# A change to a kernel

A Trainium2 kernel in raw Bass. Each change is traced through the code before it is run; then its result is given, and at the end why.

## The inputs

From the reference program:

~~~python
kernel_name = 'mk_seq_preln_d1_jaxref_r4_8678d0'
_drawn_inputs = setup_inputs
def setup_inputs(seed: int=0):
    np.random.seed(seed)
    _w = jnp.asarray
    def _L0_attn_setup():
        import math
        import jax, jax.numpy as jnp
        import numpy as np
        N_HEADS = 8
        EPS = 1e-05
        key = jax.random.key(seed)
        ks = jax.random.split(key, 5)
        B, L, D = (4, 512, 256)
        w_scale = 0.02
        return {'x': jax.random.normal(ks[0], (B, L, D), dtype=jnp.float32), 'Wq': jax.random.normal(ks[1], (D, D), dtype=jnp.float32) * w_scale, 'Wk': jax.random.normal(ks[2], (D, D), dtype=jnp.float32) * w_scale, 'Wv': jax.random.normal(ks[3], (D, D), dtype=jnp.float32) * w_scale, 'Wo': jax.random.normal(ks[4], (D, D), dtype=jnp.float32) * w_scale, 'gn_weight': jnp.ones((D,), dtype=jnp.float32), 'gn_bias': jnp.zeros((D,), dtype=jnp.float32)}
    _L0_attn_in = _L0_attn_setup()
    def _L0_ffn_setup():
        import jax, jax.numpy as jnp
        import numpy as np
        MAX_VAL = 100.0
        key = jax.random.key(seed)
        k1, k2, k3 = jax.random.split(key, 3)
        B, S, D_IN, D_OUT = (4, 2048, 256, 256)
        x = jax.random.normal(k1, (B, S, D_IN), dtype=jnp.float32)
        weights = jax.random.normal(k2, (D_OUT, D_IN), dtype=jnp.float32)
        scale = jnp.ones((D_OUT,), dtype=jnp.float32)
        bias = jax.random.normal(k3, (D_OUT,), dtype=jnp.float32)
        return {'x': x, 'weights': weights, 'scale': scale, 'bias': bias}
    _L0_ffn_in = _L0_ffn_setup()
    _d = {'L0_attn_x': _L0_attn_in['x'], 'L0_attn_Wq': _L0_attn_in['Wq'], 'L0_attn_Wk': _L0_attn_in['Wk'], 'L0_attn_Wv': _L0_attn_in['Wv'], 'L0_attn_Wo': _L0_attn_in['Wo'], 'L0_attn_gn_weight': _L0_attn_in['gn_weight'], 'L0_attn_gn_bias': _L0_attn_in['gn_bias'], 'L0_ffn_weights': _L0_ffn_in['weights'], 'L0_ffn_scale': _L0_ffn_in['scale'], 'L0_ffn_bias': _L0_ffn_in['bias']}
    _x0 = _d['L0_attn_x']
    _d['L0_attn_x'] = jax.random.normal(jax.random.fold_in(jax.random.key(seed), 1), (8, 512, 256), dtype=_x0.dtype)
    del _x0
    return _d
def setup_inputs(seed=0):
    import zlib
    import numpy as np
    out = dict(_drawn_inputs(seed))
    spreads = {'L0_attn_gn_weight': (1.0, 0.2),
     'L0_attn_gn_bias': (0.0, 0.298),
     'L0_ffn_scale': (1.0, 0.2)}
    factors = {}
    for name, (base, spread) in spreads.items():
        noise = np.random.default_rng([zlib.crc32(name.encode()), seed]).standard_normal(out[name].shape)
        drawn = base * np.exp(spread * noise) if base else spread * noise
        out[name] = jnp.asarray(drawn.astype(out[name].dtype))
    for name, factor in factors.items():
        out[name] = (out[name] * factor).astype(out[name].dtype)
    return out
~~~

## The kernel

This version passes the check below. Parts that the changes do not touch are left out, as marked.

~~~python
from contextlib import ExitStack
import numpy as np
import concourse.bass as bass
from concourse import mybir
F32 = mybir.dt.float32
F16 = mybir.dt.float16
ALU = mybir.AluOpType
ACT = mybir.ActivationFunctionType
P = 128
B = 8
L = 512
D = 256
H = 8
DH = D // H
KC = D // P
HG = P // DH
NT = L // P
EPS = 1e-5
MAX_VAL = 100.0
class Seq:
    def __init__(self, offset, turn=None):
        self.offset, self.turn = offset, turn
        self.parity = offset % 2
    def __add__(self, k):
        return Seq(self.offset + k, self.turn)
    def count(self, each, more=0):
        fixed = self.offset * each + more
        return fixed if self.turn is None else self.turn * (2 * each) + fixed
    def same_parity_count(self, each, more=0):
        fixed = self.offset // 2 * each + more
# ... lines 31 to 37 stand in the diff
    with ExitStack() as ctx:
        def sb(name, shape, dt=F32):
# ... lines 40 to 49 stand in the diff
        cols = sb("cols", [P, 4, KC])
        dq = sb("dq", [P, KC, L])
        dk = sb("dk", [P, KC, L])
        sq = sb("sq", [P, 4, P])
        ident, causal, same_head, head_avg = (sq[:, n, :] for n in range(4))
        neg_half = sb("neg_half", [P, NT])
        dve_gate, pool_gate = sb("dve_gate", [P, 1]), sb("pool_gate", [P, 1])
        xs = [sb(f"xs{p}", [P, NT, D]) for p in range(2)]
        st1 = sb("st1", [P, NT, 6])
        mv1 = sb("mv1", [P, NT, 2])
        nm1 = sb("nm1", [P, NT])
# ... lines 61 to 67 stand in the diff
        v = sb("v", [P, NT, D])
        probs = [sb(f"probs{p}", [P, HG, P]) for p in range(2)]
# ... lines 70 to 76 stand in the diff
        gve = sb("gve", [P, KC])
        grs = sb("grs", [P, KC])
        gscale = sb("gscale", [P, KC])
# ... lines 80 to 91 stand in the diff
        fT = sb("fT", [P, KC, L])
        clipped = sb("clipped", [P, NT, D])
        res = [sb(f"res{p}", [P, NT, D]) for p in range(2)]
        ps = ctx.enter_context(nc.psum_tensor("ps", [P, 8, 512], F32))
        Y, STATE, MISC = 4, 6, 7
# ... lines 97 to 103 stand in the diff
        state_ps = sem("state_ps")
        y_ps = sem("y_ps")
        xn2T_ps, ffn_ps, back_ps = sem("xn2T_ps"), sem("ffn_ps"), sem("back_ps")
        aggr1, ln1_st = sem("aggr1"), sem("ln1_st")
        q_sb, k_sb = sem("q_sb"), sem("k_sb")
        gn_st = sem("gn_st")
        x1_sb = sem("x1_sb")
# ... lines 111 to 126 stand in the diff
                odd = Seq(1, r)
                step(odd, True)
                step(odd + 1, True)
            step(Seq(B - 1), True, last=True)
            step(Seq(B), False, last=True)
        block = ctx.enter_context(nc.Block())
        @block.sync
        def _(sp):
            def load_x(s):
                if not s.is_(1):
                    sp.wait_ge(xn_ok, (s + -1).count(1))
# ... lines 138 to 151 stand in the diff
                    return
                prev = cur + -1
                if not last:
                    load_x(cur + 1)
                sp.wait_ge(res_ok, prev.count(1, 1 + FREE))
                sp.dma_start(out_v[prev.count(1)], res[prev.parity][:, :, :]).then_inc(stored[prev.parity], 16)
            steps(sp, step)
            for p in range(2):
                sp.wait_ge(stored[p], 16 * (B // 2) + FREE)
        @block.tensor
        def _(pe):
            def xn_transposes(s, kc):
                if kc == 0:
                    pe.wait_ge(xn_ok, s.count(1, 1))
# ... lines 166 to 192 stand in the diff
                    c = 2 * half + j
                    for g in range(KC):
                        mm = pe.transpose(ps[:, 2 + half, j * D + g * P:j * D + (g + 1) * P],
                                          kT[:, g, c * P:(c + 1) * P], ident)
                mm.then_inc(ktok_ps, 1)
            def scores(s, u):
                c, g = divmod(u, KC)
                for h in range(HG):
                    rows = slice(h * DH, (h + 1) * DH)
                    mm = pe.matmul(ps[:, h, 0:P], kT[rows, g, c * P:(c + 1) * P], qT[rows, g, c * P:(c + 1) * P],
                                   start=True, stop=True)
                mm.then_inc(scores_ps, 1)
            def update_state(s, c):
                if c == 0:
                    pe.wait_ge(v_sb, s.count(2, 2))
                else:
                    pe.wait_ge(state_sb, s.count(3, c))
                for g in range(KC):
                    mm = pe.matmul(ps[:, STATE, g * P:(g + 1) * P], ktok[:, c, g * P:(g + 1) * P],
                                   v[:, c, g * P:(g + 1) * P], start=(c == 0 and g == 0), stop=(c == NT - 2),
                                   skip_group_check=True)
                mm.then_inc(state_ps, 1)
            def outputs(s, u):
                c, g = divmod(u, KC)
                ys = ps[:, Y + g, c * P:(c + 1) * P]
# ... lines 218 to 221 left out
                              start=True, stop=False, skip_group_check=True)
                for h in range(HG):
# ... lines 224 to 234 stand in the diff
            def ffn(s, o):
                n = 0
                for part in (hi, lo):
                    for kc in range(KC):
                        mm = pe.matmul(ps[:, MISC, :], wsign[:, kc, o * P:(o + 1) * P], part[:, kc, :],
                                       start=(n == 0), stop=(n == 2 * KC - 1))
                        n += 1
                mm.then_inc(ffn_ps, 1)
            def back_transposes(s, half):
                for j in range(2):
                    t = 2 * half + j
                    for o in range(KC):
                        mm = pe.transpose(ps[:, MISC, j * D + o * P:j * D + (o + 1) * P],
                                          fT[:, o, t * P:(t + 1) * P], ident)
                mm.then_inc(back_ps, 1)
            def misc(n, cur, has_cur, last):
                prev = cur + -1
                has_prev = not (cur.is_(0))
                if n is None:
                    return
                if n < 2 and not last:
                    nxt = cur + 1
# ... lines 257 to 269 stand in the diff
                if n == 3:
                    pe.wait_ge(lo_sb, prev.count(2, 1))
                    xn2_transposes(prev, 1)
                if n == 4:
                    pe.wait_ge(lo_sb, prev.count(2, 2))
                    ffn(prev, 0)
                if n == 5:
                    pe.wait_ge(fT_sb, prev.count(2, 1))
                    ffn(prev, 1)
                if n == 6:
                    pe.wait_ge(fT_sb, prev.count(2, 2))
                    back_transposes(prev, 0)
# ... lines 282 to 312 stand in the diff
                    project_v(cur, 1)
                    pe.wait_ge(k_sb, cur.count(2, 2))
# ... lines 315 to 355 stand in the diff
            def ln_tile(j, src, st, aggr):
                dve.bn_stats(st[:, j, :], src[:, j, :]).then_inc(aggr, 1)
            def ln_sums(s, st, mv, nm, ve, aggr, done):
                dve.wait_ge(aggr, s.count(2 * NT, NT))
                dve.memset(dve_gate[:, :], 0.0)
                for j in range(NT):
                    dve.bn_aggr(mv[:, j, :], st[:, j, :]).then_inc(aggr, 1)
                dve.wait_ge(aggr, s.count(2 * NT, 2 * NT))
                dve.tensor_scalar(ve[:, :], mv[:, :, 1], EPS, None, ALU.add).then_inc(done, 1)
                dve.tensor_scalar(nm[:, :], mv[:, :, 0], -1.0, None, ALU.mult).then_inc(done, 1)
            def ln1(s):
                dve.wait_ge(x_in[s.parity], s.same_parity_count(16, 16))
                if not s.is_(0):
                    dve.wait_ge(xn_ok, s.count(1))
                for j in range(NT):
                    ln_tile(j, xs[s.parity], st1, aggr1)
                ln_sums(s, st1, mv1, nm1, ve1, aggr1, ln1_st)
            def ln2_tile(s, j):
# ... lines 374 to 420 stand in the diff
                                  causal.rearrange("p (a t) -> p a t", a=1).broadcast_to([P, HG, P]),
                                  ALU.mult).then_inc(masked, 1)
            def copy_state(s, c):
                dve.wait_ge(state_ps, s.count(3, c + 1))
# ... lines 425 to 430 stand in the diff
            def clip(s, half):
                dve.wait_ge(back_ps, s.count(2, half + 1))
                if half == 0 and not (s.is_(0)):
                    dve.wait_ge(res_ok, s.count(1, FREE))
                dve.tensor_scalar(clipped[:, 2 * half:2 * half + 2, :],
                                  ps[:, MISC, :].rearrange("p (j c) -> p j c", j=2),
                                  MAX_VAL, -MAX_VAL, ALU.min, ALU.max).then_inc(clip_sb, 1)
            def step(cur, has_cur, last=False):
                has_prev = not (cur.is_(0))
# ... lines 440 to 442 left out
                if has_cur:
                    decayed(cur, 0, 0, q_ps, dq, qT, q_sb)
                if has_prev:
                    gn_deviation(prev)
                if has_cur:
                    decayed(cur, 1, 0, q_ps, dq, qT, q_sb)
                if has_prev:
                    gn_variance(prev)
                    gn_affine(prev)
# ... lines 452 to 500 stand in the diff
                if has_cur:
                    act.wait_ge(x_in[cur.parity], cur.same_parity_count(16, 16))
                    if not (cur.is_(0) or cur.is_(1)):
                        act.wait_ge(res_ok, prev.count(1, FREE))
                    act.copy(x1[cur.parity][:, :, :], xs[cur.parity][:, :, :]).then_inc(x_copied, 1)
                if has_prev:
                    act.wait_ge(gn_st, prev.count(GN_STEPS, GN_STEPS))
                    for g in range(KC):
                        act.activation(yn[:, g, :], ps[:, Y + g, :], ACT.Identity, bias=gbias[:, g:g + 1],
                                       scale=gscale[:, g:g + 1]).then_inc(yn_sb, 1)
                if has_cur:
                    for half in range(2):
                        act.wait_ge(v_ps, cur.count(2, half + 1))
                        act.copy(v[:, 2 * half:2 * half + 2, :],
                                 ps[:, (MISC, STATE)[half], :].rearrange("p (j c) -> p j c", j=2)).then_inc(v_sb, 1)
                    for half in range(2):
                        act.wait_ge(ktok_ps, cur.count(2, half + 1))
                        act.copy(ktok[:, 2 * half:2 * half + 2, :],
# ... lines 519 to 526 stand in the diff
                    for o in range(KC):
                        act.wait_ge(ffn_ps, prev.count(2, o + 1))
# ... lines 529 to 535 stand in the diff
        def _(pool):
            pool.memset(neg_half[:, :], -0.5).then_inc(const_ok, 1)
# ... lines 538 to 572 stand in the diff
    ramp = np.linspace(start, stop, H).astype(np.float32)
    gamma = (np.float32(1.0) - np.exp(ramp)).astype(np.float64)
    power = np.arange(L) - L // 2
    by_head = gamma[:, None] ** power[None, :]
    decay_q = np.repeat(by_head, DH, axis=0).astype(np.float32)
    decay_k = np.repeat(1.0 / by_head, DH, axis=0).astype(np.float32)
    n = np.arange(P)
    same = (n[:, None] // DH) == (n[None, :] // DH)
    squares = np.stack([np.eye(P), n[:, None] <= n[None, :], same, same / DH]).astype(np.float32)
    return decay_q, decay_k, squares
def by_partition(vectors):
    return np.stack(vectors).reshape(len(vectors), KC, P).transpose(2, 0, 1)
def kernel(**inputs):
# ... lines 586 to 590 left out
    a = {k: _np.asarray(v) for k, v in inputs.items()}
# ... lines 592 to 598 stand in the diff
    }
# ... lines 600 to 602 left out
    build(nc, *aps, res)
    r = _run(nc, [given], core_ids=[0])
    return r.results[0]["res_out"]
~~~

## The check

Each version is built for the chip and then run in the instruction-level simulator with its race detector on. The run must end, and the outputs must be finite and agree with the reference within bounds. A version can fail by a data race, a semaphore race, a deadlock, NaN or inf, wrong values, a read of memory that it has not written, or a refusal by the build. The simulator fills memory that was never written with NaN and refuses most reads of bytes that still belong to an earlier tile. The race detector takes semaphore waits and drains, with what follows from them, as order. Queue order serves between TensorE's matmuls and transposes, except in the row-tile case below; on another engine it does not order a compute instruction's write after an earlier compute instruction's read, whatever the distance. It also counts as data races, when nothing orders them, two engines on one PSUM bank and 32-partition quadrant, reads included; two matmuls from different row tiles of one tiling mode into one bank and quadrant; and two Pool instructions in which different Q7 cores both read or both write the same 16 partitions, the cores being counted from each operand's start partition. A wait on an engine's compute instruction covers its earlier compute instructions. Most reads of SBUF or PSUM bytes last written under another tensor's name are refused, padding included.

## Change 1, to the kernel above

~~~diff
--- before.py
+++ after.py
@@ -31,7 +31,7 @@
         return fixed if self.turn is None else self.turn * each + fixed
     def is_(self, n):
         return self.turn is None and self.offset == n
-def build(nc, x, wq_t, wk_t, wv_t, wo_t, ffn_t, columns, decay_q, decay_k, squares, out):
+def build(nc, x, wq_n, wk_n, wv_n, wo_t, ffn_t, columns, decay_q, decay_k, squares, out):
     x_v = x.rearrange("b (j p) c -> b p j c", p=P)
     out_v = out.rearrange("b (j p) c -> b p j c", p=P)
     halves = lambda w: w.rearrange("(k p) n -> p k n", p=P)
@@ -40,10 +40,24 @@
             return ctx.enter_context(nc.sbuf_tensor(name, shape, dt))
         def sem(name):
             return ctx.enter_context(nc.semaphore(name))
-        wq = sb("wq", [P, KC, D])
-        wk = sb("wk", [P, KC, D])
-        wv = sb("wv", [P, KC, D])
+        wn = [sb(f"wn{m}", [P, KC, D]) for m in range(3)]
+        rowmax = sb("rowmax", [P, 3, KC])
+        rowinv = sb("rowinv", [P, 3, KC])
+        unscale = sb("unscale", [P, 3, KC])
+        unscale_v2 = sb("unscale_v2", [P, KC])
+        wscaled = [sb(f"wscaled{m}", [P, KC, D]) for m in range(3)]
+        w16 = [sb(f"w16_{m}", [P, 2, KC, D], F16) for m in range(3)]
+        w16T = [sb(f"w16T_{m}", [P, 2, KC, D], F16) for m in range(3)]
+        ident16 = sb("ident16", [P, P], F16)
         wo = sb("wo", [P, KC, D])
+        woscaled = sb("woscaled", [P, KC, D])
+        wo16 = sb("wo16", [P, 2, KC, D], F16)
+        reach = sb("reach", [P, 4])
+        reach_all = sb("reach_all", [P, 2])
+        reach_inv = sb("reach_inv", [P, 2])
+        gn_abs = sb("gn_abs", [P, 2, KC])
+        gn_cols = sb("gn_cols", [P, 2, KC])
+        out_scale = sb("out_scale", [P, 1])
         wf = sb("wf", [P, KC, D])
         wpos = sb("wpos", [P, KC, D])
         wsign = sb("wsign", [P, KC, D], F16)
@@ -61,7 +75,8 @@
         ve1 = sb("ve1", [P, NT])
         rs1 = sb("rs1", [P, NT])
         xn = sb("xn", [P, NT, D])
-        xnT = sb("xnT", [P, KC, L])
+        xh = sb("xh", [P, KC, L], F16)
+        xl = sb("xl", [P, KC, L], F16)
         qT = sb("qT", [P, KC, L])
         kT = sb("kT", [P, KC, L])
         ktok = sb("ktok", [P, NT, D])
@@ -70,7 +85,10 @@
         state = [sb(f"state{p}", [P, KC, P]) for p in range(2)]
         gst = sb("gst", [P, KC, 6])
         gmv = sb("gmv", [P, KC, 2])
+        gm = sb("gm", [P, KC])
+        gv = sb("gv", [P, KC])
         gmean = sb("gmean", [P, KC])
+        ga = sb("ga", [P, KC])
         gdev = sb("gdev", [P, KC])
         gdev2 = sb("gdev2", [P, KC])
         gz = sb("gz", [P, KC])
@@ -80,12 +98,15 @@
         gms = sb("gms", [P, KC])
         gbias = sb("gbias", [P, KC])
         yn = sb("yn", [P, KC, L])
+        yh = sb("yh", [P, KC, L], F16)
+        yl = sb("yl", [P, KC, L], F16)
         x1 = [sb(f"x1_{p}", [P, NT, D]) for p in range(2)]
         st2 = sb("st2", [P, NT, 6])
         mv2 = sb("mv2", [P, NT, 2])
         nm2 = sb("nm2", [P, NT])
         ve2 = sb("ve2", [P, NT])
         rs2 = sb("rs2", [P, NT])
+        nb2 = sb("nb2", [P, NT])
         xn2 = sb("xn2", [P, NT, D])
         hi = sb("hi", [P, KC, L], F16)
         lo = sb("lo", [P, KC, L], F16)
@@ -97,7 +118,9 @@
         w_in = sem("w_in")
         x_in = [sem(f"x_in{p}") for p in range(2)]
         stored = [sem(f"stored{p}") for p in range(2)]
-        sign_step = sem("sign_step")
+        weight_in = [sem(f"weight_in{m}") for m in range(3)]
+        set_up, w16_ok, wT_ps, wT_sb = sem("set_up"), sem("w16_ok"), sem("wT_ps"), sem("wT_sb")
+        reach_ok, reach_max, wo_ok = sem("reach_ok"), sem("reach_max"), sem("wo_ok")
         xnT_ps, q_ps, k_ps, v_ps = sem("xnT_ps"), sem("q_ps"), sem("k_ps"), sem("v_ps")
         gn_ps, wo_ps, ktok_ps = sem("gn_ps"), sem("wo_ps"), sem("ktok_ps")
         scores_ps = sem("scores_ps")
@@ -111,16 +134,20 @@
         aggr2, ln2_st = sem("aggr2"), sem("ln2_st")
         masked = sem("masked")
         state_sb = sem("state_sb")
+        xl_sb, yh_sb, yl_sb = sem("xl_sb"), sem("yh_sb"), sem("yl_sb")
         lo_sb, clip_sb = sem("lo_sb"), sem("clip_sb")
-        xnT_sb, v_sb, yn_sb, ktok_sb = sem("xnT_sb"), sem("v_sb"), sem("yn_sb"), sem("ktok_sb")
+        xh_sb, v_sb, yn_sb, ktok_sb = sem("xh_sb"), sem("v_sb"), sem("yn_sb"), sem("ktok_sb")
         hi_sb, fT_sb = sem("hi_sb"), sem("fT_sb")
         const_ok, x_copied = sem("const_ok"), sem("x_copied")
-        rs1_ok, xn_ok, grs_ok, rs2_ok, xn2_ok, res_ok = (
-            sem(n) for n in ("rs1_ok", "xn_ok", "grs_ok", "rs2_ok", "xn2_ok", "res_ok"))
+        rs1_ok, xn_ok, grs_ok, rs2_ok, nb2_ok, xn2_ok, res_ok = (
+            sem(n) for n in ("rs1_ok", "xn_ok", "grs_ok", "rs2_ok", "nb2_ok", "xn2_ok", "res_ok"))
+        xn2b_ok = sem("xn2b_ok")
         UNITS = NT * KC
-        GN_STEPS = 13
+        GN_STEPS = 16
+        UNIT = 1024.0
+        FITS = 2.0 ** 14
         FREE = 1
-        N_W = 9 * 16
+        N_W = 6 * 16
         def steps(eng, step):
             step(Seq(0), True)
             with eng.Fori(0, (B - 2) // 2) as r:
@@ -138,14 +165,15 @@
                     sp.wait_ge(x_copied, (s + -1).count(1))
                 sp.dma_start(xs[s.parity][:, :, :], x_v[s.count(1)]).then_inc(x_in[s.parity], 16)
             sp.dma_start(xs[0][:, :, :], x_v[0]).then_inc(x_in[0], 16)
-            for sbuf, dram in ((sq, squares.rearrange("n p m -> p n m")), (wq, halves(wq_t)),
-                               (dq, halves(decay_q)), (wk, halves(wk_t)), (dk, halves(decay_k)),
-                               (wv, halves(wv_t)),
-                               (cols, columns)):
+            rows = lambda w: w.rearrange("(g p) n -> p g n", p=P)
+            sp.dma_start(wn[0][:, :, :], rows(wq_n)).then_inc(weight_in[0], 16)
+            sp.dma_start(sq[:, :, :], squares.rearrange("n p m -> p n m")).then_inc(w_in, 16)
+            sp.dma_start(wn[1][:, :, :], rows(wk_n)).then_inc(weight_in[1], 16)
+            sp.dma_start(wn[2][:, :, :], rows(wv_n)).then_inc(weight_in[2], 16)
+            for sbuf, dram in ((dq, halves(decay_q)), (dk, halves(decay_k)), (cols, columns),
+                               (wo, halves(wo_t)), (wf, halves(ffn_t))):
                 sp.dma_start(sbuf[:, :, :], dram).then_inc(w_in, 16)
             sp.dma_start(xs[1][:, :, :], x_v[1]).then_inc(x_in[1], 16)
-            for sbuf, dram in ((wo, halves(wo_t)), (wf, halves(ffn_t))):
-                sp.dma_start(sbuf[:, :, :], dram).then_inc(w_in, 16)
             def step(cur, has_cur, last=False):
                 is_first = cur.is_(0)
                 if is_first:
@@ -166,27 +194,33 @@
                 for j in range(NT):
                     mm = pe.transpose(ps[:, MISC, j * P:(j + 1) * P], xn[:, j, kc * P:(kc + 1) * P], ident)
                 mm.then_inc(xnT_ps, 1)
-            def project_qk(s, w, bank, done):
-                for g in range(KC):
+            PARTS = ((0, 0), (0, 1), (1, 0))
+            def project_qk(s, m, bank, done, g):
+                n = 0
+                for pw, px in PARTS:
                     for kc in range(KC):
-                        mm = pe.matmul(ps[:, bank + g, :], w[:, kc, g * P:(g + 1) * P], xnT[:, kc, :],
-                                       start=(kc == 0), stop=(kc == KC - 1))
-                    mm.then_inc(done, 1)
-                    yield
+                        mm = pe.matmul(ps[:, bank + g, :], w16T[m][:, pw, kc, g * P:(g + 1) * P],
+                                       (xh, xl)[px][:, kc, :], start=(n == 0), stop=(n == 3 * KC - 1))
+                        n += 1
+                mm.then_inc(done, 1)
             def project_v(s, half):
                 bank = (MISC, STATE)[half]
                 for j in range(2):
-                    for kc in range(KC):
-                        t = 2 * half + j
-                        mm = pe.matmul(ps[:, bank, j * D:(j + 1) * D], xnT[:, kc, t * P:(t + 1) * P],
-                                       wv[:, kc, :], start=(kc == 0), stop=(kc == KC - 1))
+                    t, n = 2 * half + j, 0
+                    for px, pw in PARTS:
+                        for kc in range(KC):
+                            mm = pe.matmul(ps[:, bank, j * D:(j + 1) * D], (xh, xl)[px][:, kc, t * P:(t + 1) * P],
+                                           w16T[2][:, pw, kc, :], start=(n == 0), stop=(n == 3 * KC - 1))
+                            n += 1
                 mm.then_inc(v_ps, 1)
             def out_projection(s, half):
                 for j in range(2):
-                    t = 2 * half + j
-                    for kc in range(KC):
-                        mm = pe.matmul(ps[:, half, j * D:(j + 1) * D], yn[:, kc, t * P:(t + 1) * P],
-                                       wo[:, kc, :], start=(kc == 0), stop=(kc == KC - 1))
+                    t, n = 2 * half + j, 0
+                    for py, pw in PARTS:
+                        for kc in range(KC):
+                            mm = pe.matmul(ps[:, Y + half, j * D:(j + 1) * D], (yh, yl)[py][:, kc, t * P:(t + 1) * P],
+                                           wo16[:, pw, kc, :], start=(n == 0), stop=(n == 3 * KC - 1))
+                            n += 1
                 mm.then_inc(wo_ps, 1)
             def k_transposes(s, half):
                 for j in range(2):
@@ -224,11 +258,12 @@
                     mm = pe.matmul(ps[h * DH:(h + 1) * DH, Y + g, c * P:(c + 1) * P],
                                    v[:, c, g * P + h * DH:g * P + (h + 1) * DH], probs[u % 2][:, h, :],
                                    start=(c == 0), stop=True, skip_group_check=True)
-                if u == UNITS - 1:
+                if c == NT - 1:
                     mm.then_inc(y_ps, 1)
             def xn2_transposes(s, kc):
                 if kc == 0:
                     pe.wait_ge(xn2_ok, s.count(1, 1 + FREE))
+                    pe.wait_ge(xn2b_ok, s.count(1, 1))
                 for j in range(NT):
                     mm = pe.transpose(ps[:, MISC, j * P:(j + 1) * P], xn2[:, j, kc * P:(kc + 1) * P], ident)
                 mm.then_inc(xn2T_ps, 1)
@@ -257,13 +292,13 @@
                     if n == 0:
                         pe.wait_ge(v_sb, cur.count(2, 1))
                     else:
-                        pe.wait_ge(xnT_sb, nxt.count(2, 1))
+                        pe.wait_ge(xl_sb, nxt.count(2, 1))
                     xn_transposes(nxt, n)
                 if not has_prev:
                     return
                 if n == 2:
                     if not last:
-                        pe.wait_ge(xnT_sb, cur.count(2, 4))
+                        pe.wait_ge(xl_sb, cur.count(2, 4))
                     elif has_cur:
                         pe.wait_ge(v_sb, cur.count(2, 1))
                     xn2_transposes(prev, 0)
@@ -282,31 +317,30 @@
                 if n == 7:
                     pe.wait_ge(clip_sb, prev.count(2, 1 + FREE))
                     back_transposes(prev, 1)
-            MISC_AT = {1: 1, 2: None, 3: 2, 4: 3, 5: 4, 6: 5, 7: 6}
+            MISC_AT = (1, None, 2, 3, 4, 5, 6, 7)
             def step(cur, has_cur, last=False):
-                has_prev = not (cur.is_(0))
+                has_prev = not cur.is_(0)
                 prev = cur + -1
                 if has_cur:
-                    pe.wait_ge(xnT_sb, cur.count(2, 2))
+                    pe.wait_ge(xl_sb, cur.count(2, 2))
                     if has_prev:
                         pe.wait_ge(masked, cur.count(UNITS))
-                    q = project_qk(cur, wq, 0, q_ps)
-                    next(q)
-                if has_prev:
-                    pe.wait_ge(gn_st, prev.count(GN_STEPS, 4))
+                    for g in range(KC):
+                        project_qk(cur, 0, 0, q_ps, g)
+                if has_prev:
+                    pe.wait_ge(gn_st, prev.count(GN_STEPS, 6))
                     if not cur.is_(1):
                         pe.wait_ge(clip_sb, prev.count(2, FREE))
-                    pe.matmul(ps[:, MISC, 0:KC], head_avg, gmv[:, :, 0], start=True, stop=True).then_inc(gn_ps, 1)
-                if has_cur:
-                    next(q)
-                if has_prev:
-                    pe.wait_ge(gn_st, prev.count(GN_STEPS, 8))
+                    pe.matmul(ps[:, MISC, 0:KC], head_avg, gm[:, :], start=True, stop=True).then_inc(gn_ps, 1)
+                if has_cur:
+                    project_qk(cur, 1, 2, k_ps, 0)
+                if has_prev:
+                    pe.wait_ge(gn_st, prev.count(GN_STEPS, 10))
                     pe.matmul(ps[:, MISC, 0:KC], head_avg, gz[:, :], start=True, stop=True).then_inc(gn_ps, 1)
                 if has_cur:
-                    for _ in project_qk(cur, wk, 2, k_ps):
-                        pass
+                    project_qk(cur, 1, 2, k_ps, 1)
                     if has_prev:
-                        pe.wait_ge(gn_st, prev.count(GN_STEPS, 9))
+                        pe.wait_ge(gn_st, prev.count(GN_STEPS, 11))
                     project_v(cur, 0)
                     if has_prev:
                         pe.wait_ge(state_sb, cur.count(3))
@@ -315,41 +349,46 @@
                     for half in range(2):
                         k_transposes(cur, half)
                 if has_prev:
-                    pe.wait_ge(yn_sb, prev.count(2, 2))
-                    for half in range(2):
-                        if has_cur:
-                            pe.wait_ge(q_sb, cur.count(2, 1 + half))
-                        else:
-                            pe.wait_ge(masked, prev.count(UNITS, UNITS))
-                        out_projection(prev, half)
+                    if cur.is_(1):
+                        pe.wait_ge(wo_ok, 1)
+                    pe.wait_ge(yl_sb, prev.count(2, 2))
+                    out_projection(prev, 0)
+                if has_cur:
+                    pe.wait_ge(q_sb, cur.count(2, 2))
+                    pe.wait_ge(ktok_sb, cur.count(2, 2))
+                    scores(cur, 0)
+                if has_prev:
+                    out_projection(prev, 1)
                 if has_cur:
                     misc(0, cur, has_cur, last)
-                    pe.wait_ge(ktok_sb, cur.count(2, 2))
                     update_state(cur, 0)
-                    if has_prev:
-                        pe.wait_ge(x1_sb, prev.count(2, 2))
-                    else:
-                        pe.wait_ge(q_sb, 2)
-                    scores(cur, 0)
                     for u in range(UNITS):
                         c, g = divmod(u, KC)
-                        if g == 0 and 0 < c < NT - 1:
-                            update_state(cur, c)
-                        if u:
-                            misc(MISC_AT[u], cur, has_cur, last)
                         pe.wait_ge(masked, cur.count(UNITS, u + 1))
                         if u + 1 < UNITS:
                             scores(cur, u + 1)
+                        if has_prev and c == 0:
+                            pe.wait_ge(x1_sb, prev.count(2, 1 + g))
                         outputs(cur, u)
-                    misc(7, cur, has_cur, last)
+                        if g == 0 and 0 < c < NT - 1:
+                            update_state(cur, c)
+                        misc(MISC_AT[u], cur, has_cur, last)
                 else:
                     for n in range(2, 8):
                         misc(n, cur, has_cur, last)
-            pe.wait_ge(w_in, N_W)
+            for m in range(3):
+                pe.wait_ge(w16_ok, m + 1)
+                bank = ps[:, m, :].bitcast(F16).rearrange("p (h k d) -> p h k d", h=2, k=KC)
+                for part in range(2):
+                    for kc in range(KC):
+                        for g in range(KC):
+                            mm = pe.transpose(bank[:, part, kc, g * P:(g + 1) * P],
+                                              w16[m][:, part, g, kc * P:(kc + 1) * P], ident16[:, :])
+                mm.then_inc(wT_ps, 1)
             xn_transposes(Seq(0), 0)
-            pe.wait_ge(xnT_sb, 1)
+            pe.wait_ge(xl_sb, 1)
             xn_transposes(Seq(0), 1)
-            pe.wait_ge(sign_step, 2)
+            pe.wait_ge(wT_sb, 3)
             steps(pe, step)
         @block.vector
         def _(dve):
@@ -374,47 +413,57 @@
                 dve.wait_ge(x1_sb, s.count(2, 1 + j // 2))
                 if j == 0 and not s.is_(0):
                     dve.wait_ge(xn2_ok, s.count(1, FREE))
+                    dve.wait_ge(xn2T_ps, s.count(2, FREE))
                 ln_tile(j, x1[s.parity], st2, aggr2)
             def ln2_sums(s):
                 ln_sums(s, st2, mv2, nm2, ve2, aggr2, ln2_st)
             def decayed(s, g, bank, seen, table, dst, done):
                 dve.wait_ge(seen, s.count(2, g + 1))
                 dve.tensor_tensor(dst[:, g, :], ps[:, bank + g, :], table[:, g, :], ALU.mult).then_inc(done, 1)
+            def gn_row(s, g):
+                dve.wait_ge(y_ps, s.count(2, g + 1))
+                dve.bn_stats(gst[:, g, :], ps[:, Y + g, :]).then_inc(gn_st, 1)
             def gn_rows(s):
-                dve.wait_ge(y_ps, s.count(1, 1))
-                for g in range(KC):
-                    dve.bn_stats(gst[:, g, :], ps[:, Y + g, :]).then_inc(gn_st, 1)
                 dve.wait_ge(gn_st, s.count(GN_STEPS, 2))
                 dve.memset(dve_gate[:, :], 0.0)
                 for g in range(KC):
                     dve.bn_aggr(gmv[:, g, :], gst[:, g, :]).then_inc(gn_st, 1)
+                dve.wait_ge(gn_st, s.count(GN_STEPS, 4))
+                dve.tensor_tensor(gm[:, :], gmv[:, :, 0], unscale[:, 2, :], ALU.mult).then_inc(gn_st, 1)
+                dve.tensor_tensor(gv[:, :], gmv[:, :, 1], unscale_v2[:, :], ALU.mult).then_inc(gn_st, 1)
             def gn_deviation(s):
                 dve.wait_ge(gn_ps, s.count(2, 1))
-                dve.wait_ge(gn_st, s.count(GN_STEPS, 4))
+                dve.tensor_tensor(gdev[:, :], ps[:, MISC, 0:KC], gm[:, :], ALU.subtract).then_inc(gn_st, 1)
                 dve.tensor_copy(gmean[:, :], ps[:, MISC, 0:KC]).then_inc(gn_st, 1)
-                dve.wait_ge(gn_st, s.count(GN_STEPS, 5))
-                dve.tensor_tensor(gdev[:, :], gmv[:, :, 0], gmean[:, :], ALU.subtract).then_inc(gn_st, 1)
-                dve.wait_ge(gn_st, s.count(GN_STEPS, 6))
+                dve.wait_ge(gn_st, s.count(GN_STEPS, 8))
                 dve.tensor_tensor(gdev2[:, :], gdev[:, :], gdev[:, :], ALU.mult).then_inc(gn_st, 1)
-                dve.wait_ge(gn_st, s.count(GN_STEPS, 7))
-                dve.tensor_tensor(gz[:, :], gdev2[:, :], gmv[:, :, 1], ALU.add).then_inc(gn_st, 1)
+                dve.wait_ge(gn_st, s.count(GN_STEPS, 9))
+                dve.tensor_tensor(gz[:, :], gdev2[:, :], gv[:, :], ALU.add).then_inc(gn_st, 1)
             def gn_variance(s):
                 dve.wait_ge(gn_ps, s.count(2, 2))
                 dve.tensor_scalar(gve[:, :], ps[:, MISC, 0:KC], EPS, None, ALU.add).then_inc(gn_st, 1)
             def gn_affine(s):
                 dve.wait_ge(grs_ok, s.count(1, 1))
-                dve.tensor_tensor(gscale[:, :], grs[:, :], cols[:, 0, :], ALU.mult).then_inc(gn_st, 1)
-                dve.wait_ge(gn_st, s.count(GN_STEPS, 10))
-                dve.tensor_tensor(gms[:, :], gmean[:, :], gscale[:, :], ALU.mult).then_inc(gn_st, 1)
-                dve.wait_ge(gn_st, s.count(GN_STEPS, 11))
-                dve.tensor_tensor(gbias[:, :], cols[:, 1, :], gms[:, :], ALU.subtract).then_inc(gn_st, 2)
+                dve.tensor_tensor(ga[:, :], grs[:, :], gn_cols[:, 0, :], ALU.mult).then_inc(gn_st, 1)
+                dve.wait_ge(gn_st, s.count(GN_STEPS, 12))
+                dve.tensor_tensor(gscale[:, :], ga[:, :], unscale[:, 2, :], ALU.mult).then_inc(gn_st, 1)
+                dve.tensor_tensor(gms[:, :], gmean[:, :], ga[:, :], ALU.mult).then_inc(gn_st, 1)
+                dve.wait_ge(gn_st, s.count(GN_STEPS, 14))
+                dve.tensor_tensor(gbias[:, :], gn_cols[:, 1, :], gms[:, :], ALU.subtract).then_inc(gn_st, 2)
+            def split_yn(s):
+                for g in range(KC):
+                    dve.wait_ge(yn_sb, s.count(2, g + 1))
+                    dve.tensor_copy(yh[:, g, :], yn[:, g, :]).then_inc(yh_sb, 1)
+                for g in range(KC):
+                    dve.wait_ge(yh_sb, s.count(2, g + 1))
+                    dve.tensor_tensor(yl[:, g, :], yn[:, g, :], yh[:, g, :], ALU.subtract).then_inc(yl_sb, 1)
             def residual(s, half):
                 dve.wait_ge(wo_ps, s.count(2, half + 1))
                 if half == 0:
                     dve.wait_ge(x_copied, s.count(1, 1))
                 j = slice(2 * half, 2 * half + 2)
-                dve.tensor_tensor(x1[s.parity][:, j, :], ps[:, half, :].rearrange("p (j c) -> p j c", j=2),
-                                  x1[s.parity][:, j, :], ALU.add).then_inc(x1_sb, 1)
+                dve.scalar_tensor_tensor(x1[s.parity][:, j, :], ps[:, Y + half, :].rearrange("p (j c) -> p j c", j=2),
+                                         out_scale[:, :], x1[s.parity][:, j, :], ALU.mult, ALU.add).then_inc(x1_sb, 1)
             def mask(s, u):
                 dve.wait_ge(scores_ps, s.count(UNITS, u + 1))
                 dve.tensor_tensor(probs[u % 2][:, :, :], ps[:, 0:HG, 0:P],
@@ -425,6 +474,9 @@
                 dve.tensor_tensor(state[c % 2][:, :, :], ps[:, STATE, 0:KC * P].rearrange("p (g n) -> p g n", g=KC),
                                   same_head.rearrange("p (a t) -> p a t", a=1).broadcast_to([P, KC, P]),
                                   ALU.mult).then_inc(state_sb, 1)
+            def xn_low(s, kc):
+                dve.wait_ge(xh_sb, s.count(2, kc + 1))
+                dve.tensor_tensor(xl[:, kc, :], ps[:, MISC, :], xh[:, kc, :], ALU.subtract).then_inc(xl_sb, 1)
             def low_part(s, kc):
                 dve.wait_ge(hi_sb, s.count(2, kc + 1))
                 dve.tensor_tensor(lo[:, kc, :], ps[:, MISC, :], hi[:, kc, :], ALU.subtract).then_inc(lo_sb, 1)
@@ -452,49 +504,103 @@
                 if has_cur:
                     for g in range(KC):
                         decayed(cur, g, 2, k_ps, dk, kT, k_sb)
+                if has_prev:
+                    split_yn(prev)
                 if not last:
                     ln1(cur + 1)
                 if has_prev:
                     residual(prev, 0)
-                    ln2_tile(prev, 0)
+                if not has_cur:
                     residual(prev, 1)
-                if has_cur:
-                    for u in range(UNITS):
-                        c, g = divmod(u, KC)
-                        mask(cur, u)
-                        if g == 0 and c < NT - 1:
-                            copy_state(cur, c)
-                        if has_prev:
-                            if u == 0:
-                                ln2_tile(prev, 1)
-                                ln2_tile(prev, 2)
-                            if u == 1:
-                                ln2_tile(prev, 3)
-                                ln2_sums(prev)
-                            if u in (3, 4):
-                                low_part(prev, u - 3)
-                            if u == 7:
-                                clip(prev, 0)
-                                clip(prev, 1)
-                else:
-                    for j in range(1, NT):
+                    for j in range(NT):
                         ln2_tile(prev, j)
                     ln2_sums(prev)
                     low_part(prev, 0)
                     low_part(prev, 1)
                     clip(prev, 0)
                     clip(prev, 1)
+                    return
+                for u in range(UNITS):
+                    c, g = divmod(u, KC)
+                    mask(cur, u)
+                    if g == 0 and c < NT - 1:
+                        copy_state(cur, c)
+                    if u == 0:
+                        if has_prev:
+                            residual(prev, 1)
+                        if not last:
+                            xn_low(cur + 1, 0)
+                        if has_prev:
+                            ln2_tile(prev, 0)
+                    if u == 1:
+                        if not last:
+                            xn_low(cur + 1, 1)
+                        if has_prev:
+                            for j in range(1, NT):
+                                ln2_tile(prev, j)
+                            ln2_sums(prev)
+                    if u in (3, 4) and has_prev:
+                        low_part(prev, u - 3)
+                    if u == 7:
+                        gn_row(cur, 0)
+                        if has_prev:
+                            clip(prev, 0)
+                            clip(prev, 1)
+                        gn_row(cur, 1)
             ln1(Seq(0))
+            chain = [0]
+            def after(ins):
+                chain[0] += 1
+                ins.then_inc(set_up, 1)
+                dve.wait_ge(set_up, chain[0])
+            dve.wait_ge(w_in, 16)
+            after(dve.tensor_copy(ident16[:, :], ident))
+            for m in range(3):
+                dve.wait_ge(weight_in[m], 16)
+                after(dve.tensor_reduce(rowmax[:, m, :], wn[m][:, :, :], mybir.AxisListType.X, ALU.max,
+                                        apply_absolute_value=True))
+                after(dve.tensor_scalar(unscale[:, m, :], rowmax[:, m, :], 1e-30, 1.0 / UNIT, ALU.max, ALU.mult))
+                after(dve.reciprocal(rowinv[:, m, :], unscale[:, m, :]))
+                for g in range(KC):
+                    ins = dve.tensor_scalar(wscaled[m][:, g, :], wn[m][:, g, :], rowinv[:, m, g:g + 1], None,
+                                            ALU.mult)
+                after(ins)
+                after(dve.tensor_copy(w16[m][:, 0, :, :], wscaled[m][:, :, :]))
+                dve.tensor_tensor(w16[m][:, 1, :, :], wscaled[m][:, :, :], w16[m][:, 0, :, :],
+                                  ALU.subtract).then_inc(w16_ok, 1)
+                if m == 0:
+                    xn_low(Seq(0), 0)
+                    xn_low(Seq(0), 1)
             dve.wait_ge(w_in, N_W)
-            dve.tensor_scalar(wpos[:, :, :], wf[:, :, :], 0.0, 2.0, ALU.is_ge, ALU.mult).then_inc(sign_step, 1)
-            dve.wait_ge(sign_step, 1)
-            dve.tensor_scalar(wsign[:, :, :], wpos[:, :, :], -1.0, None, ALU.add).then_inc(sign_step, 1)
+            after(dve.tensor_tensor(unscale_v2[:, :], unscale[:, 2, :], unscale[:, 2, :], ALU.mult))
+            for table, m in ((dq, 0), (dk, 1)):
+                for g in range(KC):
+                    ins = dve.tensor_scalar(table[:, g, :], table[:, g, :], unscale[:, m, g:g + 1], None, ALU.mult)
+            after(ins)
+            after(dve.tensor_reduce(reach[:, 0:1], wo[:, :, :], mybir.AxisListType.XY, ALU.max,
+                                    apply_absolute_value=True))
+            after(dve.tensor_scalar(gn_abs[:, :, :], cols[:, 0:2, :], -1.0, None, ALU.mult))
+            after(dve.tensor_tensor(gn_abs[:, :, :], gn_abs[:, :, :], cols[:, 0:2, :], ALU.max))
+            after(dve.scalar_tensor_tensor(reach[:, 2:4], gn_abs[:, 0, :], float(L * DH) ** 0.5, gn_abs[:, 1, :],
+                                           ALU.mult, ALU.add))
+            dve.tensor_reduce(reach[:, 1:2], reach[:, 2:4], mybir.AxisListType.X, ALU.max).then_inc(reach_ok, 1)
+            dve.wait_ge(reach_max, 1)
+            after(dve.tensor_scalar(reach_all[:, :], reach_all[:, :], 1e-30, None, ALU.max))
+            after(dve.reciprocal(reach_inv[:, :], reach_all[:, :]))
+            after(dve.tensor_scalar(out_scale[:, :], reach_all[:, 0:1], reach_all[:, 1:2], 1.0 / (UNIT * FITS),
+                                    ALU.mult, ALU.mult))
+            after(dve.tensor_scalar(woscaled[:, :, :], wo[:, :, :], reach_inv[:, 0:1], UNIT, ALU.mult, ALU.mult))
+            after(dve.tensor_scalar(gn_cols[:, :, :], cols[:, 0:2, :], reach_inv[:, 1:2], FITS, ALU.mult, ALU.mult))
+            after(dve.tensor_copy(wo16[:, 0, :, :], woscaled[:, :, :]))
+            after(dve.tensor_tensor(wo16[:, 1, :, :], woscaled[:, :, :], wo16[:, 0, :, :], ALU.subtract))
+            after(dve.tensor_scalar(wpos[:, :, :], wf[:, :, :], 0.0, 2.0, ALU.is_ge, ALU.mult))
+            dve.tensor_scalar(wsign[:, :, :], wpos[:, :, :], -1.0, None, ALU.add).then_inc(wo_ok, 1)
             steps(dve, step)
         @block.scalar
         def _(act):
-            def copy_xnT(s, kc):
+            def copy_xh(s, kc):
                 act.wait_ge(xnT_ps, s.count(2, kc + 1))
-                act.copy(xnT[:, kc, :], ps[:, MISC, :]).then_inc(xnT_sb, 1)
+                act.copy(xh[:, kc, :], ps[:, MISC, :]).then_inc(xh_sb, 1)
             def step(cur, has_cur, last=False):
                 has_prev = not (cur.is_(0))
                 prev = cur + -1
@@ -519,8 +625,15 @@
                                  ps[:, 2 + half, :].rearrange("p (j c) -> p j c", j=2)).then_inc(ktok_sb, 1)
                 if not last:
                     for kc in range(KC):
-                        copy_xnT(cur + 1, kc)
-                if has_prev:
+                        copy_xh(cur + 1, kc)
+                if has_prev:
+                    act.wait_ge(nb2_ok, prev.count(1, 1))
+                    if not prev.is_(0):
+                        act.wait_ge(xn2T_ps, prev.count(2, FREE))
+                    for j in range(NT // 2, NT):
+                        ins = act.activation(xn2[:, j, :], x1[prev.parity][:, j, :], ACT.Identity,
+                                             bias=nb2[:, j:j + 1], scale=rs2[:, j:j + 1])
+                    ins.then_inc(xn2b_ok, 1)
                     for kc in range(KC):
                         act.wait_ge(xn2T_ps, prev.count(2, kc + 1 + FREE))
                         act.copy(hi[:, kc, :], ps[:, MISC, :]).then_inc(hi_sb, 1)
@@ -529,7 +642,11 @@
                         act.activation(fT[:, o, :], ps[:, MISC, :], ACT.Identity, bias=cols[:, 3, o:o + 1],
                                        scale=cols[:, 2, o:o + 1]).then_inc(fT_sb, 1)
             for kc in range(KC):
-                copy_xnT(Seq(0), kc)
+                copy_xh(Seq(0), kc)
+            for m in range(3):
+                act.wait_ge(wT_ps, m + 1)
+                act.copy(w16T[m][:, :, :, :].rearrange("p h k d -> p (h k d)"),
+                         ps[:, m, :].bitcast(F16)).then_inc(wT_sb, 1)
             act.wait_ge(w_in, N_W)
             steps(act, step)
         @block.gpsimd
@@ -538,35 +655,46 @@
             for done in (res_ok, xn2_ok, xn2T_ps, clip_sb, *stored):
                 pool.sem_inc(done, FREE)
             pool.wait_ge(const_ok, 1)
-            def normalize(s, src, nm, ve, rs, dst, st, rs_ok, done, used, free=0):
-                pool.wait_ge(st, s.count(2, 2))
-                pool.tensor_tensor(rs[:, :], ve[:, :], neg_half[:, :], ALU.pow).then_inc(rs_ok, 1)
-                pool.wait_ge(rs_ok, s.count(1, 1))
-                if not (s.is_(0)):
-                    pool.wait_ge(used, s.count(2, free))
+            def norm1(s):
+                pool.wait_ge(ln1_st, s.count(2, 2))
+                pool.tensor_tensor(rs1[:, :], ve1[:, :], neg_half[:, :], ALU.pow).then_inc(rs1_ok, 1)
+                pool.wait_ge(rs1_ok, s.count(1, 1))
+                if not s.is_(0):
+                    pool.wait_ge(xnT_ps, s.count(2))
                 pool.tensor_tensor(pool_gate[:, :], neg_half[:, 0:1], neg_half[:, 0:1], ALU.add)
                 for j in range(NT):
-                    ins = pool.tensor_scalar(dst[:, j, :], src[:, j, :], nm[:, j:j + 1], rs[:, j:j + 1],
+                    ins = pool.tensor_scalar(xn[:, j, :], xs[s.parity][:, j, :], nm1[:, j:j + 1], rs1[:, j:j + 1],
                                              ALU.add, ALU.mult)
-                ins.then_inc(done, 1)
-            def norm1(s):
-                normalize(s, xs[s.parity], nm1, ve1, rs1, xn, ln1_st, rs1_ok, xn_ok, xnT_ps)
+                ins.then_inc(xn_ok, 1)
+            def norm2(s):
+                pool.wait_ge(ln2_st, s.count(2, 2))
+                pool.tensor_tensor(rs2[:, :], ve2[:, :], neg_half[:, :], ALU.pow).then_inc(rs2_ok, 1)
+                pool.wait_ge(rs2_ok, s.count(1, 1))
+                if not s.is_(0):
+                    pool.wait_ge(xn2T_ps, s.count(2, FREE))
+                pool.tensor_tensor(nb2[:, :], nm2[:, :], rs2[:, :], ALU.mult).then_inc(nb2_ok, 1)
+                for j in range(NT // 2):
+                    ins = pool.tensor_scalar(xn2[:, j, :], x1[s.parity][:, j, :], nm2[:, j:j + 1], rs2[:, j:j + 1],
+                                             ALU.add, ALU.mult)
+                ins.then_inc(xn2_ok, 1)
             def step(cur, has_cur, last=False):
                 has_prev = not (cur.is_(0))
                 prev = cur + -1
                 if has_prev:
-                    pool.wait_ge(gn_st, prev.count(GN_STEPS, 9))
+                    pool.wait_ge(gn_st, prev.count(GN_STEPS, 11))
                     pool.tensor_tensor(grs[:, :], gve[:, :], neg_half[:, 0:KC], ALU.pow).then_inc(grs_ok, 1)
                 if not last:
                     norm1(cur + 1)
                 if has_prev:
-                    normalize(prev, x1[prev.parity], nm2, ve2, rs2, xn2, ln2_st, rs2_ok, xn2_ok, xn2T_ps, FREE)
+                    norm2(prev)
                     pool.wait_ge(clip_sb, prev.count(2, 2 + FREE))
                     if not prev.is_(0):
                         pool.wait_ge(stored[prev.parity], prev.same_parity_count(16, FREE))
                     pool.tensor_tensor(res[prev.parity][:, :, :], clipped[:, :, :], x1[prev.parity][:, :, :],
                                        ALU.add).then_inc(res_ok, 1)
             norm1(Seq(0))
+            pool.wait_ge(reach_ok, 1)
+            pool.partition_all_reduce(reach_all[:, :], reach[:, 0:2], P, bass.bass_isa.ReduceOp.max).then_inc(reach_max, 1)
             steps(pool, step)
 def constants():
     start, stop = np.log(1.0 / 32.0), np.log(1.0 / 512.0)
@@ -592,7 +720,7 @@
     decay_q, decay_k, squares = constants()
     given = {
         "x": a["L0_attn_x"],
-        "wq_t": a["L0_attn_Wq"].T, "wk_t": a["L0_attn_Wk"].T, "wv_t": a["L0_attn_Wv"].T,
+        "wq": a["L0_attn_Wq"], "wk": a["L0_attn_Wk"], "wv": a["L0_attn_Wv"],
         "wo_t": a["L0_attn_Wo"].T, "ffn_t": a["L0_ffn_weights"].T,
         "columns": by_partition([a["L0_attn_gn_weight"], a["L0_attn_gn_bias"], a["L0_ffn_scale"], a["L0_ffn_bias"]]),
         "decay_q": decay_q, "decay_k": decay_k, "squares": squares,
~~~

### Trace

**1. The diff, in order.**
- Buffers: wq/wk/wv become `wn`. New are `w16` and `w16T` (fp16 high and low parts), `xh`/`xl`, `yh`/`yl`, `wo16`, `reach*`, `unscale`, `gm`/`gv`/`ga` and `nb2`.
- Semaphores: `weight_in[m]`, `w16_ok`, `wT_ps`, `wT_sb`, `xl_sb`, `reach_*`, `wo_ok`, `xn2b_ok` and others. `GN_STEPS` becomes 16 and `N_W` becomes 96.
- SP: new load order, with `sq` first on `w_in`.
- PE: three-term projections, `out_projection` in banks 4 and 5, `y_ps` twice per sequence, a new unit loop, and a prologue that transposes the weights in banks 0 to 2.
- DVE: GroupNorm with unscaling, `split_yn`, `xn_low`, a reordered step and a long setup chain.
- ACT: `copy_xh`, copies of `w16T`, and half of `xn2`.
- Pool: `norm2` split in two, and `partition_all_reduce`.

**2. Counts.** `N_W = 6 * 16`: the DMAs on `w_in` are sq, dq, dk, cols, wo and wf, which is 6, so 96 agrees. `gn_st` per sequence: bn_stats 2, bn_aggr to 4, gm and gv to 6, gdev and gmean to 8, gdev2 9, gz 10, gve 11, ga 12, gscale 13, gms 14, gbias adds 2 for 16. The waits at 6, 10, 11 and 16 on PE, Pool and ACT match.

**3. Does the early wait on `w_in` identify its DMA?** DVE has `dve.wait_ge(w_in, 16)` before `dve.tensor_copy(ident16[:, :], ident)`. SP issues sq, dq, dk, cols, wo and wf on that one semaphore, and no printed wait stands between them. The Trainium skill's DMA page warns that with two DMAs in flight on one semaphore, early engine completions of the later one can fill the count. So 16 need not mean that sq has landed. The per-m `weight_in` semaphores avoid this; sq does not. Whether the detector treats increments from one SP queue as ordered is not shown. This stays a possible semaphore race.

**4. Prologue on PE.** The old `pe.wait_ge(w_in, N_W)` goes. In its place, in program order:
- m = 0: `pe.wait_ge(w16_ok, 1)`, eight transposes into bank 0, `wT_ps` = 1.
- m = 1: `pe.wait_ge(w16_ok, 2)`, bank 1.
- m = 2: `pe.wait_ge(w16_ok, 3)`, bank 2.
- Only then `xn_transposes(Seq(0), 0)`, which raises `xnT_ps` to 1, then `pe.wait_ge(xl_sb, 1)`, then kc = 1.

Layout: a 2 KiB bank seen as fp16 is 1024 elements, 2 × 2 × 256, and every output run is 128 elements on a 4-byte boundary. That agrees with the PSUM page on 2-byte transposes.

**5. Prologue on DVE, by hand.** `ln1(Seq(0))` finishes on x alone, so Pool's `norm1(Seq(0))` can raise `xn_ok`. Then `ident16`. At m = 0: rowmax, unscale, rowinv, wscaled, the high part, and the low part with `.then_inc(w16_ok, 1)`, so `w16_ok` = 1. Still inside the loop comes `if m == 0: xn_low(Seq(0), 0)`, whose first line is `dve.wait_ge(xh_sb, s.count(2, kc + 1))`, that is `xh_sb >= 1`.

Who raises `xh_sb`? Only `copy_xh` on ACT, after `act.wait_ge(xnT_ps, 1)`. Who raises `xnT_ps`? Only `xn_transposes` on PE.

**6. Does the chain close on itself?** PE takes m = 0 with `w16_ok` = 1 and stops at m = 1 on `w16_ok >= 2`. The second increment comes from DVE's trip m = 1, which follows `xn_low(Seq(0), 0)` in DVE's stream. DVE waits for `xh_sb` 1, ACT for `xnT_ps` 1, and PE cannot reach `xn_transposes` before `w16_ok` 3. PE waits on DVE, DVE on ACT, ACT on PE.

Could anything break it? `FREE` is pre-added by Pool only to `res_ok, xn2_ok, xn2T_ps, clip_sb, *stored`, and none of the three semaphores is there. ACT's own prologue calls `copy_xh` for Seq(0) before any `wT_ps` wait, so it offers no other way in. PE's reorder window pulls LDWEIGHTS ahead, but the tensor engine page keeps matmuls in program order, and the waits are in its stream. No data value or timing enters. The cycle holds on every schedule.

**7. The remaining prologue.** Pool waits for `reach_ok`, which DVE raises later, so Pool stalls too. SP's x loads for steps 0 and 1 are issued, and a later `load_x` would wait. All five streams end blocked.

**8. Steady state, banks.** `out_projection` into Y + half follows `yl_sb` at 2, which follows ACT's reads of both Y banks through `yn_sb`. `outputs` at c = 0 waits for `x1_sb` at 1 + g, after the residual has read that bank. `scores(cur, 0)` over banks 0 to 3 waits for `q_sb` and `ktok_sb`, and `k_sb` precedes the k transposes. These close.

**9. Steady state, waits.** At u = 2, PE runs `scores(3)`, `outputs(2)` and `update_state(1)`, then misc 2. DVE's `copy_state(1)` needs `state_ps` 2 from that `update_state`, which needs `state_sb` 1 from `copy_state(0)`. No cycle. Misc 1 at u = 0 needs `xl_sb` for kc = 0, which DVE gives before mask 1. At u = 7, `gn_row(cur, 0)` needs `outputs(6)`, and clip 0 needs misc 6 at u = 6. Both are ahead. The state buffers also close: `copy_state(2)` rewrites `state[0]` only after `state_ps` 3, behind `outputs` of u = 2 and 3. The lines of `outputs` that read the state are left out.

**10. Operands.** `scalar_tensor_tensor` takes one PSUM tensor and a `[P, 1]` SBUF scalar, which is legal on VectorE. The scaling algebra agrees: gm, gv and gscale carry unscale, and `out_scale` undoes UNIT × FITS. The Trainium skill does not say how `partition_all_reduce` is built.

**11. Weighing.** Two faults are in view. The shared `w_in` count of 16 comes earlier in DVE's stream, but it depends on completion order and on how the detector treats one queue. The cycle of step 6 is certain: the weight transposes for m = 1 and 2 stand before the first transposes of xn on PE, while DVE consumes that xn after m = 0. The forecast is a hang in the prologue, with a semaphore race on `w_in` as the main alternative.

Verdict before the run: it deadlocks (chance of passing: 3 in 100).

### Result

The version failed with a semaphore race.

~~~text
SemaphoreRace: DVE (I-1163) waits for semaphore $100 w_in >= 16, which can be met by SP (I-54) (incremented it to 16) and also by SP (I-61) (incremented it to 96): on hardware the wait may pass after either.
~~~

## Trying a fix

Step 3 found it: `w_in` >= 16 is DVE's wait before `ident16`; I-54 is likely the sq DMA, I-61 the last of six, at 96. A repair gives sq its own semaphore, leaving 80 on `w_in`. Step 6's cycle is cut too, by `xn_low(Seq(0), ...)` after m = 2.

~~~diff
--- before.py
+++ after.py
@@ -120,4 +120,5 @@
         stored = [sem(f"stored{p}") for p in range(2)]
         weight_in = [sem(f"weight_in{m}") for m in range(3)]
+        sq_in = sem("sq_in")
         set_up, w16_ok, wT_ps, wT_sb = sem("set_up"), sem("w16_ok"), sem("wT_ps"), sem("wT_sb")
         reach_ok, reach_max, wo_ok = sem("reach_ok"), sem("reach_max"), sem("wo_ok")
@@ -148,5 +149,5 @@
         FITS = 2.0 ** 14
         FREE = 1
-        N_W = 6 * 16
+        N_W = 5 * 16
         def steps(eng, step):
             step(Seq(0), True)
@@ -168,5 +169,5 @@
             rows = lambda w: w.rearrange("(g p) n -> p g n", p=P)
             sp.dma_start(wn[0][:, :, :], rows(wq_n)).then_inc(weight_in[0], 16)
-            sp.dma_start(sq[:, :, :], squares.rearrange("n p m -> p n m")).then_inc(w_in, 16)
+            sp.dma_start(sq[:, :, :], squares.rearrange("n p m -> p n m")).then_inc(sq_in, 16)
             sp.dma_start(wn[1][:, :, :], rows(wk_n)).then_inc(weight_in[1], 16)
             sp.dma_start(wn[2][:, :, :], rows(wv_n)).then_inc(weight_in[2], 16)
@@ -554,5 +555,5 @@
                 ins.then_inc(set_up, 1)
                 dve.wait_ge(set_up, chain[0])
-            dve.wait_ge(w_in, 16)
+            dve.wait_ge(sq_in, 16)
             after(dve.tensor_copy(ident16[:, :], ident))
             for m in range(3):
@@ -569,5 +570,5 @@
                 dve.tensor_tensor(w16[m][:, 1, :, :], wscaled[m][:, :, :], w16[m][:, 0, :, :],
                                   ALU.subtract).then_inc(w16_ok, 1)
-                if m == 0:
+                if m == 2:
                     xn_low(Seq(0), 0)
                     xn_low(Seq(0), 1)
~~~

Only the sq load raises `sq_in`, so 16 identifies it; PE's reads of ident follow through `w16_ok`. The five other loads give 80, the new `N_W`. With `w16_ok` at 3 before DVE waits on `xh_sb`, PE reaches the transposes of xn and the prologue can end. The risk is a fault the first stop hid, in the steady state, in left-out lines or in `partition_all_reduce`; the printed waits appear to close. Chance of passing: 77 in 100.

The patched version passed the check.

The pass bears out the repair of `w_in`; the cycle was never run alone, so the `xn_low` hunk is unproven by itself, and the patched version was not run on a chip. The patch cures the race and keeps the change. It gives up having `xn_low(Seq(0), ...)` between the first and second weights on DVE; moving both `xn_transposes` calls on PE, with the wait on `xl_sb` between them, to just after m = 0's weight transposes would keep that.

## Why change 1 failed

A wait for a count is safe from an increment it did not count if that increment is ordered after the wait or after the counted ones. The other five loads were ordered after neither: SP issues all six with no wait between them, and the Trainium skill's DMA page has the engines of a DMA finish independently. Before the change each printed wait on this semaphore asked for the full total of nine loads.

With the cycle of step 6 cut, the result on a chip could be wrong too (not run): by that page the wait can pass while part of `sq` is stale, so `ident16` could be wrong and with it the transposed weights.

The trace in hindsight. Step 3 found the fault and left it open: "Whether the detector treats increments from one SP queue as ordered is not shown." The check's text leans against it: it takes semaphore waits and drains as order and grants queue order between TensorE instructions, and it grants none to the increments of DMAs from one SP queue. Step 11 then ranked the race as dependent on completion order, although the detector reports the possibility itself, and DVE meets this wait before the wait at `xn_low(Seq(0), 0)`.

The cycle of steps 5 and 6 does follow from the printed code, but no run shows it, since the race ended the first one. The patched version does not have it: DVE raises `w16_ok` to 3 before it waits on `xh_sb`.

To carry over. When a change adds a wait for part of the count on a semaphore that several DMAs in flight increment, treat it as a semaphore race unless every increment left out of the count is ordered after the wait or after the counted increments. A wait for the full total, or a semaphore of its own for the load, also serves. Rank it by where its wait stands in the stream, ahead of a later deadlock.
